# A change to a kernel

A Trainium2 kernel in raw Bass for eight cores. Each change is traced through the code before it is run; then its result is given, and at the end why.

## The inputs

From the reference program:

~~~python
kernel_name = 'mk_seq_postln_d1_jaxref_2048_d12554'
def setup_inputs(seed: int = 0):
    np.random.seed(seed)
    _w = jnp.asarray
    def _L0_attn_setup():
        import jax, jax.numpy as jnp
        import numpy as np
        B, S, H = (4, 2048, 2048)
        key = jax.random.key(seed)
        k1, k2, k3 = jax.random.split(key, 3)
        xav_qkv = float(np.sqrt(6.0 / (H + 3 * H)))
        xav_out = float(np.sqrt(6.0 / (H + H)))
        return {'hidden_states': jax.random.normal(k1, (B, S, H), dtype=jnp.float32), 'w_qkv': jax.random.uniform(k2, (3 * H, H), minval=-xav_qkv, maxval=xav_qkv, dtype=jnp.float32), 'b_qkv': jnp.zeros((3 * H,), dtype=jnp.float32), 'w_out': jax.random.uniform(k3, (H, H), minval=-xav_out, maxval=xav_out, dtype=jnp.float32), 'b_out': jnp.zeros((H,), dtype=jnp.float32)}
    _L0_attn_in = _L0_attn_setup()
    def _L0_ffn_setup():
        import jax, jax.numpy as jnp
        import numpy as np
        BLOCK = 64
        def dequant4bit(q, scale):
            return (q.astype(jnp.float32) - 7.5) * jnp.repeat(scale, BLOCK, axis=1)
        key = jax.random.key(seed)
        ks = jax.random.split(key, 11)
        B, S, D, H, R = (4, 2048, 2048, 8192, 16)
        return {'x1': jax.random.normal(ks[0], (B, S, D), jnp.float32), 'w_up_q': jax.random.randint(ks[1], (H, D), 0, 16, dtype=jnp.int32), 'w_up_scale': jax.random.uniform(ks[2], (H, D // BLOCK), jnp.float32) * 0.02, 'b_up': jax.random.normal(ks[3], (H,), jnp.float32) * 0.01, 'w_up_lora_a': jax.random.normal(ks[4], (D, R), jnp.float32) * 0.02, 'w_up_lora_b': jax.random.normal(ks[5], (R, H), jnp.float32) * 0.02, 'w_down_q': jax.random.randint(ks[6], (D, H), 0, 16, dtype=jnp.int32), 'w_down_scale': jax.random.uniform(ks[7], (D, H // BLOCK), jnp.float32) * 0.02, 'b_down': jax.random.normal(ks[8], (D,), jnp.float32) * 0.01, 'w_down_lora_a': jax.random.normal(ks[9], (H, R), jnp.float32) * 0.02, 'w_down_lora_b': jax.random.normal(ks[10], (R, D), jnp.float32) * 0.02}
    _L0_ffn_in = _L0_ffn_setup()
    _d = {
        "L0_attn_hidden_states": _L0_attn_in["hidden_states"],
        "L0_attn_w_qkv": _L0_attn_in["w_qkv"],
        "L0_attn_b_qkv": _L0_attn_in["b_qkv"],
        "L0_attn_w_out": _L0_attn_in["w_out"],
        "L0_attn_b_out": _L0_attn_in["b_out"],
        "L0_ffn_w_up_q": _L0_ffn_in["w_up_q"],
        "L0_ffn_w_up_scale": _L0_ffn_in["w_up_scale"],
        "L0_ffn_b_up": _L0_ffn_in["b_up"],
        "L0_ffn_w_up_lora_a": _L0_ffn_in["w_up_lora_a"],
        "L0_ffn_w_up_lora_b": _L0_ffn_in["w_up_lora_b"],
        "L0_ffn_w_down_q": _L0_ffn_in["w_down_q"],
        "L0_ffn_w_down_scale": _L0_ffn_in["w_down_scale"],
        "L0_ffn_b_down": _L0_ffn_in["b_down"],
        "L0_ffn_w_down_lora_a": _L0_ffn_in["w_down_lora_a"],
        "L0_ffn_w_down_lora_b": _L0_ffn_in["w_down_lora_b"],
    }
    _x0 = _d["L0_attn_hidden_states"]
    _d["L0_attn_hidden_states"] = jax.random.normal(jax.random.fold_in(jax.random.key(seed), 1), (4, 2048, 2048), dtype=_x0.dtype)
    del _x0
    return _d
~~~

## The kernel

This version passes the check below. Parts that the changes do not touch are left out, as marked.

~~~python
import contextlib
import numpy as np
import concourse.bass as bass
import concourse.mybir as mybir
from concourse.bass_utils import run_bass_kernel_spmd
F32 = mybir.dt.float32
BF16 = mybir.dt.bfloat16
I8 = mybir.dt.int8
AF = mybir.ActivationFunctionType
ALU = mybir.AluOpType
AX = mybir.AxisListType
EPS = 1e-5
D, T, TO, FF, R = 2048, 2048, 1024, 8192, 16
DC = D // 128
NT = TO // 128
RSQH = float(1.0 / np.sqrt(D))
NGRP = 4
SCRATCH = 4096
def build_program():
    nc = bass.Bass("TRN2", target_bir_lowering=False, dynamic_dma_scratch_size=SCRATCH)
    dram = nc.dram_tensor
    xq = dram("xq", [4, 128, 4, TO], F32, kind="ExternalInput")
    xo = dram("xo", [4, 128, 4, TO], F32, kind="ExternalInput")
    xk = dram("xk", [8, 128, DC, 2, 128], F32, kind="ExternalInput")
    xr = dram("xr", [NT, 128, D], F32, kind="ExternalInput")
# ... lines 26 to 30 left out
    bo = dram("bo", [1, D], F32, kind="ExternalInput")
# ... lines 32 to 42 left out
    LIMIT = 224960
    ARENA = nc.bump_sbuf(LIMIT)[0]
    SIZES = {F32: 4, BF16: 2, I8: 1}
    A0, B0, C0, D0, L0 = 0, 65536, 131072, 163840, 196608
    def at(name, shape, dtype, off):
        cols = int(np.prod(shape[1:]))
        assert off % 32 == 0 and off + cols * SIZES[dtype] <= LIMIT, name
        return nc.alloc_sbuf_tensor_at(name, shape, dtype, offset=ARENA + off)
# ... lines 51 to 54 left out
    s_z = [at(f"s_z{i}", [128, D], F32, A0 + 8192 * i if i < 5 else B0 + 8192 * (i - 5)) for i in range(NT)]
# ... lines 56 to 79 left out
    s_w0 = at("s_w0", [128, 4, 512], F32, C0 + 16384)
    s_wq = at("s_wq", [128, 2, 4, 4, 512], BF16, D0)
    s_g = at("s_g", [128, DC, TO], BF16, D0)
    s_px = at("s_px", [128, DC, TO], BF16, D0)
    s_x1t = at("s_x1t", [128, NT, 4, DC, 32], BF16, D0)
    s_wd = [[at(f"s_wd{db}{hf}", [128, 8, 512], BF16, off) for hf, off in enumerate(offs)]
            for db, offs in enumerate(((A0 + 40960, A0 + 49152), (A0 + 57344, B0 + 57344),
                                       (D0, D0 + 8192), (D0 + 16384, D0 + 24576)))]
    s_ss = at("s_ss", [128, 2, 4, 8, 128], BF16, L0)
    s_u = at("s_u", [128, 2, 2, 512], F32, L0 + 16384)
    s_p = at("s_p", [128, 2, T], BF16, L0 + 16384)
    s_ca = [at("s_ca0", [128, 512], F32, L0 + 24576), at("s_ca1", [128, 512], F32, B0 + 32768)]
    s_bo = at("s_bo", [128, D], F32, L0 + 8192)
    s_wu = at("s_wu", [128, 4, DC, 128], BF16, L0)
    s_q8u = at("s_q8u", [128, 2, DC, 128], I8, L0 + 16384)
    s_su = at("s_su", [128, 2, 128], F32, L0 + 20480)
    s_adn = at("s_adn", [128, 64, 32], BF16, L0 + 21504)
    M0 = L0 + 26624
    s_bqkv = at("s_bqkv", [128, 3 * DC], F32, M0)
    s_bup = at("s_bup", [128, 64], F32, M0 + 192)
    s_one = at("s_one", [128, 1], F32, M0 + 448)
    s_eps = at("s_eps", [128, 1], F32, M0 + 480)
    s_c = at("s_c", [128, 16], F32, M0 + 512)
    s_mx = at("s_mx", [128, 2, 4], F32, M0 + 576)
    s_sm = at("s_sm", [128, 2, 4], F32, M0 + 608)
    s_m1 = at("s_m1", [128, 2, 8], F32, M0 + 640)
    s_bn = at("s_bn", [128, NT, 4, 6], F32, M0 + 704)
    s_mv = at("s_mv", [128, NT, 8], F32, M0 + 1472)
    def quads(ahead):
        out = []
        for x in range(0, 8, 2):
            if x == 0 or x > ahead:
                for n in range(x, max(x + 2, ahead + 2) if x == 0 else x + 2):
                    out += [(n, 1), (n, 2)]
            out += [(x, 6), (x, 5), (x + 1, 6), (x + 1, 5), (x, 7), (x, 3), (x + 1, 7), (x + 1, 3), (x, 4), (x + 1, 4)]
        return out
    G, PX, CT = 0, 1, 2
    orders = [quads(0), quads(2), quads(0)]
    done = [{k: 56 * s + n + 1 for n, k in enumerate(orders[s])} for s in range(3)]
    pt_c = s_pt[:, :, :, :, :].rearrange("p n a c j -> p c (n a) j")
    tp_c = [s_tp[:, k].rearrange("p n a c j -> p c (n a) j") for k in range(3)]
    x1_c = s_x1t[:, :, :, :, :].rearrange("p n a c j -> p c (n a) j")
    g_n = s_g[:, :, :].rearrange("p c (n q) -> p c n q", q=128)
    px_n = s_px[:, :, :].rearrange("p c (n q) -> p c n q", q=128)
    ct_n = s_ct[:, :, :, :].rearrange("p n c q -> p c n q")
    NDMA = 4
    with contextlib.ExitStack() as stack:
        en = stack.enter_context
        pb = [en(nc.psum_tensor(f"pb{i}", [128, 512], F32)) for i in range(8)]
        def S(name):
            return en(nc.semaphore(name))
        def SS(name, n):
            return [S(f"{name}{i}") for i in range(n)]
        d_bias, d_bup = S("d_bias"), S("d_bup")
        d_x0, d_xp = SS("d_x0_", 4), [None] + SS("d_xp", 3)
        d_w0, d_wq = SS("d_w0_", 4), [[None] + SS("d_wq0_", 3)] + [SS(f"d_wq{g}_", 4) for g in range(1, 4)]
        d_wkv, d_xo, d_xk = SS("d_wkv", 8), SS("d_xo", 4), SS("d_xk", 8)
        d_wo = SS("d_wo", 8)
        d_pt, d_xr, d_x1t = SS("d_pt", NDMA), SS("d_xr", NT), SS("d_x1t", NDMA)
        v_tp, v_pt, a_pt, v_tx, v_xc, a_xc, a_x1b = (S(n) for n in ("v_tp", "v_pt", "a_pt", "v_tx", "v_xc", "a_xc", "a_x1b"))
        d_bo, d_bd, d_adn, d_aup, d_bupl, d_bdnl = (S(n) for n in ("d_bo", "d_bd", "d_adn", "d_aup", "d_bupl", "d_bdnl"))
        v_nrm0, v_bns = S("v_nrm0"), S("v_bns")
        d_q8u, d_su = SS("d_q8u", 2), SS("d_su", 2)
        d_q8d, d_sd = SS("d_q8d", 3), SS("d_sd", 2)
        d_y = SS("d_y", 2)
        v_const, v_x0, a_w0 = S("v_const"), S("v_x0"), S("a_w0")
        p_q, a_q, v_q = S("p_q"), S("a_q"), S("v_q")
        v_cacc, p_c, v_c = S("v_cacc"), S("p_c"), S("v_c")
        p_st = S("p_st")
        a_p1, a_p6, a_p5, a_c21 = S("a_p1"), S("a_p6"), S("a_p5"), S("a_c21")
        v_c11, v_c22, v_c12 = S("v_c11"), S("v_c22"), S("v_c12")
        v_s1, v_s2, v_s3, v_s4, v_tt = S("v_s1"), S("v_s2"), S("v_s3"), S("v_s4"), S("v_tt")
        p_s, v_mx, v_sm, a_exp, v_nrm = S("p_s"), S("v_mx"), S("v_sm"), S("a_exp"), S("v_nrm")
        g_bo, p_o, v_z, v_bn, a_std, v_ln, v_x1b, a_x1 = (S(n) for n in ("g_bo", "p_o", "v_z", "v_bn", "a_std", "v_ln", "v_x1b", "a_x1"))
        p_t1, a_t1, v_wu, p_wu, p_up, a_up = (S(n) for n in ("p_t1", "a_t1", "v_wu", "p_wu", "p_up", "a_up"))
        v_bd, v_wd, p_t2, v_t2, p_dn, v_dn = (S(n) for n in ("v_bd", "v_wd", "p_t2", "v_t2", "p_dn", "v_dn"))
        v_bn2, a_std2, v_ln2, v_y, a_y = (S(n) for n in ("v_bn2", "a_std2", "v_ln2", "v_y", "a_y"))
        LAST = NGRP - 1
        def last_order():
            out = [(i, db) for i in range(4) for db in (0, 1)]
            out += [(i, db) for i in range(4) for db in (2, 3)]
            return out + [(i, db) for i in range(4, NT) for db in range(4)]
        def wait_pt(e, tiles):
            for n in tiles:
                if n < NDMA:
                    e.wait_ge(d_pt[n], 256)
                else:
                    e.wait_ge(v_pt, 8 * (n - NDMA + 1))
                    e.wait_ge(a_pt, 8 * (n - NDMA + 1))
        def wait_x1(e, tiles):
            for n in tiles:
                if n < NDMA:
                    e.wait_ge(d_x1t[n], 256)
                else:
                    e.wait_ge(v_xc, 8 * (n - NDMA + 1))
                    e.wait_ge(a_xc, 8 * (n - NDMA + 1))
        def gpsimd_prog(e):
            e.wait_ge(d_w0[0], 16)
            for n in range(1, 4):
                e.dma_start(s_wq[:, 0, n, :, :], wq[0, n, :, :, :]).then_inc(d_wq[0][n], 16)
            for g in range(1, 4):
                e.dma_start(s_xq[:, 4 * g:4 * g + 4, :], xq[g, :, :, :]).then_inc(d_xp[g], 16)
                for n in range(4):
                    if g >= 2:
                        e.wait_ge(p_q, 32 * (g - 2) + 8 * (n + 1))
                    e.dma_start(s_wq[:, g % 2, n, :, :], wq[g, n, :, :, :]).then_inc(d_wq[g][n], 16)
            for j in range(4):
                e.dma_start(s_wk[j][:, :, :, :], wk[j, :, :, :, :]).then_inc(d_wkv[j], 16)
            e.wait_ge(v_q, 96)
            for j in range(4, 8):
                e.dma_start(s_wk[j][:, :, :, :], wk[j, :, :, :, :]).then_inc(d_wkv[j], 16)
            for j in range(4):
                e.wait_ge(p_st, done[G][(j // 2 * 2 + 1, 4)])
                e.wait_ge(v_s4, j // 2 * 2 + 2)
                e.dma_start(s_xo[:, 4 * j:4 * j + 4, :], xo[j, :, :, :]).then_inc(d_xo[j], 16)
            e.wait_ge(p_st, 56)
            for j in range(4):
                e.dma_start(s_xk[j][:, :, :, :], xk[j, :, :, :, :]).then_inc(d_xk[j], 16)
            e.wait_ge(p_s, 32)
            for j in range(5, 8):
                e.dma_start(s_xk[j][:, :, :, :], xk[j, :, :, :, :]).then_inc(d_xk[j], 16)
            wait_pt(e, range(NT))
            e.dma_start(s_xk[4][:, :, :, :], xk[4, :, :, :, :]).then_inc(d_xk[4], 16)
            for j in range(4):
                e.dma_start(s_wv[j][:, :, :, :], wv[j, :, :, :, :]).then_inc(d_wkv[j], 16)
            e.wait_ge(p_st, 112)
            for j in (0, 1, 2, 3, 4):
                e.dma_start(s_wo0[:, 2 * j:2 * j + 2, :], wo[j, :, :, :]).then_inc(d_wo[j], 16)
            for j in (4, 5):
                e.wait_ge(p_st, done[CT][(1, 4)])
                e.dma_start(s_wv[j - 4][:, :, :, :], wv[j, :, :, :, :]).then_inc(d_wkv[j], 16)
            for j in (5, 6):
                e.dma_start(s_wo1[:, 2 * j - 10:2 * j - 8, :], wo[j, :, :, :]).then_inc(d_wo[j], 16)
            for j in (6, 7):
                e.wait_ge(p_st, done[CT][(3, 4)])
                e.dma_start(s_wv[j - 4][:, :, :, :], wv[j, :, :, :, :]).then_inc(d_wkv[j], 16)
            e.dma_start(s_wo1[:, 4:6, :], wo[7, :, :, :]).then_inc(d_wo[7], 16)
            e.wait_ge(p_st, 168)
            e.wait_ge(d_bo, 16)
            e.dma_start(s_adn[:, :, :], adn[:, :, :]).then_inc(d_adn, 16)
            for i in range(NT):
                e.wait_ge(d_xr[i], 16)
                e.tensor_add(s_z[i][:, :], s_z[i][:, :], s_bo[:, :]).then_inc(g_bo, 1)
            wait_x1(e, range(0, 2))
            e.dma_start(s_aup[:, :, :], aup[:, :, :]).then_inc(d_aup, 16)
            wait_x1(e, range(2, 6))
            e.dma_start(s_bdnl[:, :], bdnl[:, :]).then_inc(d_bdnl, 16)
            wait_x1(e, range(6, NT))
            e.dma_start(s_bupl[:, :, :], bupl[:, :, :]).then_inc(d_bupl, 16)
        def load_up(e, u):
            if u >= 2:
                e.wait_ge(v_wu, u - 1)
            e.dma_start(s_q8u[:, u % 2, :, :], upq[u, :, :].rearrange("p (c m) -> p c m", m=128)).then_inc(d_q8u[u % 2], 16)
            e.dma_start(s_su[:, u % 2, :], ups[u, :, :]).then_inc(d_su[u % 2], 16)
        def load_dn(e, n):
# ... lines 235 to 244 left out
                e.wait_ge(v_wd, n - 2)
            e.dma_start(s_q8d[:, n % 3, :, :], dnq[g, db, hf, :, :].rearrange("p (c m) -> p c m", m=512)).then_inc(d_q8d[n % 3], 16)
        def sync_prog(e):
            for c in range(4):
                e.dma_start(s_x0[:, c, :], xq[0, :, c, :]).then_inc(d_x0[c], 16)
            e.dma_start(s_bqkv[:, :], bqkv[:, :]).then_inc(d_bias, 16)
            e.dma_start(s_bup[:, :], bup[:, :]).then_inc(d_bup, 16)
            for n in range(NDMA):
                e.wait_ge(v_tp, n + 1)
                for a in range(4):
                    for m in range(4):
                        e.dma_start(s_pt[32 * m:32 * m + 32, n, a], s_pu[32 * a:32 * a + 32, n % 2, m]).then_inc(d_pt[n], 16)
            for i in (4, 0, 1):
                if i == 4:
                    e.wait_ge(p_s, 32)
                else:
                    e.wait_ge(p_st, done[CT][(5, 4)])
                e.dma_start(s_z[i][:, :], xr[i, :, :]).then_inc(d_xr[i], 16)
            e.wait_ge(p_st, done[CT][(7, 3)])
            e.wait_ge(v_c12, 24)
            e.wait_ge(v_c22, 24)
            e.dma_start(s_bo[:, :], bo[0:1, :].to_broadcast([128, D])).then_inc(d_bo, 16)
            e.wait_ge(p_st, 168)
            for i in (2, 3, 5, 6, 7):
                e.dma_start(s_z[i][:, :], xr[i, :, :]).then_inc(d_xr[i], 16)
            load_up(e, 0)
            load_up(e, 1)
            load_up(e, 2)
            load_up(e, 3)
            for i in range(NDMA):
                e.wait_ge(v_tx, i + 1)
                for a in range(4):
                    for m in range(4):
                        e.dma_start(s_x1t[32 * m:32 * m + 32, i, a], s_xu[i][32 * a:32 * a + 32, m]).then_inc(d_x1t[i], 16)
            wait_x1(e, range(2, 4))
            e.dma_start(s_bd[:, :], bd[0:1, :].to_broadcast([128, D])).then_inc(d_bd, 16)
            n = 0
            for g in range(NGRP):
                for q in range(4):
                    k = (0, 1, 1, 2)[q] if g == 0 else 1
                    for _ in range(k):
                        load_dn(e, n)
                        n += 1
                    if 4 * g + q + 1 < 16:
# ... lines 289 to 293 left out
            for m, i in enumerate(range(NT)):
                e.wait_ge(v_y, i + 1)
                e.dma_start(y[i * 128:i * 128 + 128, 0:1024], s_z[i][:, 0:1024]).then_inc(d_y[0], 16)
                e.wait_ge(a_y, i + 1)
                e.dma_start(y[i * 128:i * 128 + 128, 1024:2048], s_z[i][:, 1024:2048]).then_inc(d_y[1], 16)
            e.wait_ge(d_y[0], 16 * NT)
            e.wait_ge(d_y[1], 16 * NT)
        def quads_pe(e, s, w, d_w, act, tt):
            half = (slice(0, 16), slice(16, 32)) if s == PX else (slice(0, 512), slice(512, 1024))
            for x, p in orders[s]:
# ... lines 304 to 306 left out
                if p == 1:
                    e.wait_ge(d_w[x], 32 if s == CT else 16)
                    if x >= 4:
                        e.wait_ge(a_c21, k - 3)
# ... lines 311 to 318 left out
                elif p == 2:
                    if x >= 4:
                        e.wait_ge(v_c12, k - 3)
                    elif s == G:
                        e.wait_ge(v_q, 96 - 3 + x)
                    elif s == PX:
                        e.wait_ge(a_exp, 29 + x)
                    else:
                        e.wait_ge(v_c12, 8 + 5 + x)
                        e.wait_ge(a_c21, 16)
                    out, lhs, rhs = cb, wx[:, 8:16, 0, :], act[:, 8:16, half[0]]
# ... lines 330 to 348 left out
                else:
                    e.wait_ge(v_c22, k + 1)
                    if x == 0:
                        e.wait_ge(v_tt, (4, 20, 28)[s])
                    out, lhs, rhs = a, wx[:, 8:16, 1, :], tt[3]
                for c in range(8):
# ... lines 355 to 360 left out
                    mm = e.matmul(out[:, :], lhs[:, c, :], rhs[:, c], start=(c == 0 and p in (1, 2, 5)),
                                  stop=(c == 7), skip_group_check=True)
                mm.then_inc(p_st, 1)
        def tensor_prog(e):
            for c in range(4):
# ... lines 366 to 390 left out
            for n in range(NT):
                if n == 1:
                    e.wait_ge(v_cacc, 2 * DC)
                    e.wait_ge(v_const, 2)
                    e.wait_ge(v_c12, 8)
                    for i in range(NT):
                        mm = e.matmul(pb[7][:, i:i + 1], s_ca[i // 4][:, i % 4 * 128:i % 4 * 128 + 128], s_one[:, 0:1],
                                      start=True, stop=True)
                    mm.then_inc(p_c, 1)
                for kb in range(4):
                    k = 4 * n + kb
                    if k < 8:
                        if k < 4:
                            e.wait_ge(a_c21, 5 + k)
                        else:
                            e.wait_ge(v_c12, 1 + k)
                        if k == 7:
                            e.wait_ge(v_c, 2)
                    else:
                        e.wait_ge(a_exp, k - 7)
                    for c in range(DC):
# ... lines 412 to 417 left out
                        if n == 4 and kb == 0 and c == 0:
                            e.wait_ge(v_c12, 8)
                            e.wait_ge(v_c22, 8)
                        s_x = s_xq if kb < 2 else s_xo
                        mm = e.matmul(pb[k % 8][:, :], s_g[:, c, n * 128:n * 128 + 128],
# ... lines 423 to 449 left out
            for g in range(NGRP):
                for Q in range(4 * g, 4 * g + 4):
                    for b in range(2):
# ... lines 453 to 455 left out
                        for j in range(4):
# ... lines 457 to 459 left out
                            if Q == 0:
                                e.wait_ge(v_z, 24 + bank + 1)
                                if b == 1 and j < 2:
                                    e.wait_ge(a_t1, j + 1)
# ... lines 464 to 472 left out
                        if k == 0:
                            e.wait_ge(d_aup, 16)
                            for bb in range(2):
                                e.wait_ge(v_z, 28 + bb + 1)
                                if bb == 1:
                                    wait_x1(e, range(4, NT))
# ... lines 479 to 482 left out
                                mm.then_inc(p_t1, 1)
                            e.wait_ge(d_bupl, 16)
                            e.wait_ge(a_t1, 1)
                        for j in range(4):
# ... lines 487 to 489 left out
                def low_rank_in():
                    e.wait_ge(a_up, 32 * g + 32)
                    for b in range(2):
                        for s in range(4):
                            for j in range(4):
                                c = 4 * s + j
                                mm = e.matmul(pb[6 + b][32 * j:32 * j + 32, :], s_adn[:, 16 * g + c, :],
                                              s_x2[:, c, b * 512:b * 512 + 512], start=(s == 0), stop=(s == 3),
                                              tile_position=(0, 32 * j))
                        mm.then_inc(p_t2, 1)
                order = last_order() if g == LAST else [(i, db) for db in range(4) for i in range(NT)]
                for n, (i, db) in enumerate(order):
# ... lines 502 to 519 left out
                    if n == 2:
                        e.wait_ge(d_bdnl, 16)
                        e.wait_ge(v_t2, 2 * NGRP)
                    for m in range(3) if n == 2 else range(n, n + 1 if n > 2 else n):
# ... lines 524 to 526 left out
        def quads_act(e, s, dest):
            if s == CT:
                e.wait_ge(d_bias, 16)
            for x, p in orders[s]:
# ... lines 531 to 533 left out
                if p in (2, 3, 7):
                    continue
                e.wait_ge(p_st, done[s][(x, p)])
                if p == 1:
                    if s == PX and x < 2:
# ... lines 539 to 541 left out
                    if x >= 2 and not (s == PX and x < 4):
                        e.wait_ge(v_c22, k - 1)
                    if s > 0 and x < 2 and s != PX:
                        e.wait_ge(v_c22, k - 1)
                    sem, out, src, row = a_p1, u15, a, x
                elif p == 6:
                    if x >= 2 or s == CT:
                        e.wait_ge(v_c12, k - 1)
                    sem, out, src, row = a_p6, u2, a, x
                elif p == 5:
                    e.wait_ge(v_c11, k + 3 if s == PX and x < 2 else k + 1)
                    sem, out, src, row = a_p5, u15, cb, 8 + x
                else:
# ... lines 555 to 561 left out
        def copy_p(e, n):
            e.wait_ge(v_tp, n + 1)
            for a in range(2, 4):
                for m in range(4):
                    e.activation(s_pt[32 * m:32 * m + 32, n, a], s_pu[32 * a:32 * a + 32, n % 2, m], AF.Copy).then_inc(a_pt, 1)
        def copy_x1(e, n):
            e.wait_ge(v_tx, n + 1)
            for a in range(2, 4):
                for m in range(4):
                    e.activation(s_x1t[32 * m:32 * m + 32, n, a], s_xu[n][32 * a:32 * a + 32, m], AF.Copy).then_inc(a_xc, 1)
        def scalar_prog(e):
            for c in range(4):
# ... lines 574 to 577 left out
            for t in range(32):
                e.wait_ge(p_q, t + 1)
                e.activation(s_qacc[:, t, :], pb[t % 8][:, :], AF.Copy).then_inc(a_q, 1)
            quads_act(e, G, g_n)
            for n in range(NT):
# ... lines 583 to 587 left out
                p_v = s_p[:, n % 2, :].rearrange("p (m c i) -> p c m i", m=4, i=32)
                for kb in range(4):
                    e.activation(p_v[:, 4 * kb:4 * kb + 4], pb[(4 * n + kb) % 8][:, :].rearrange("p (c m i) -> p c m i", m=4, i=32), AF.Exp,
                                 bias=s_m1[:, n % 2, 2:3], scale=RSQH,
                                 accum_out=s_sm[:, n % 2, kb:kb + 1]).then_inc(a_exp, 1)
            copy_p(e, NT - 1)
            quads_act(e, PX, px_n)
            quads_act(e, CT, ct_n)
            e.wait_ge(v_const, 2)
            for i in range(NT):
                e.wait_ge(v_bn, 5 * i + 5)
                e.activation(s_mv[:, i, 2:3], s_mv[:, i, 1:2], AF.Sqrt, bias=s_eps[:, 0:1]).then_inc(a_std, 1)
                if i < NT - 1:
                    e.wait_ge(v_ln, 2 * i + 2)
                    e.activation(s_x1b[:, i, :].rearrange("p (m c k) -> p c m k", m=4, k=32),
                                 s_z[i][:, :].rearrange("p (c m k) -> p c m k", m=4, k=32), AF.Identity,
                                 bias=s_mv[:, i, 4:5], scale=s_mv[:, i, 3:4]).then_inc(a_x1b, 1)
                    e.wait_ge(a_x1b, i + 1)
                else:
                    e.wait_ge(v_x1b, 1)
                if i >= NDMA:
                    copy_x1(e, i)
                e.activation(s_z[i][:, :], s_z[i][:, :], AF.Identity, bias=s_mv[:, i, 4:5],
                             scale=s_mv[:, i, 3:4]).then_inc(a_x1, 1)
            e.wait_ge(d_bup, 16)
            for b in range(2):
                e.wait_ge(p_t1, b + 1)
                e.activation(s_t1[:, b * 512:b * 512 + 512], pb[4 + b][:, :], AF.Copy).then_inc(a_t1, 1)
            for g in range(NGRP):
                for Q in range(4 * g, 4 * g + 4):
                    for b in range(2):
                        k = 2 * Q + b
                        for j in range(4):
# ... lines 621 to 626 left out
            for i in range(NT):
                e.wait_ge(v_bn2, 5 * i + 5)
                e.activation(s_mv[:, i, 2:3], s_mv[:, i, 1:2], AF.Sqrt, bias=s_eps[:, 0:1]).then_inc(a_std2, 1)
                e.wait_ge(v_ln2, 2 * i + 2)
                e.activation(s_z[i][:, 1024:2048], s_z[i][:, 1024:2048], AF.Identity, bias=s_mv[:, i, 4:5],
                             scale=s_mv[:, i, 3:4]).then_inc(a_y, 1)
        def sums_w(e, s, x0, w, d_w):
            k = 8 * s + x0
            if x0 > 0:
                e.wait_ge(p_st, done[s][(x0 - 1, 3)])
            elif s > 0:
                e.wait_ge(p_st, done[s - 1][(7, 3)])
            for x in (x0, x0 + 1):
                wx, ss = w[x % len(w)], s_ss[:, x % 2]
                e.wait_ge(d_w[x], 32 if s == CT else 16)
                e.tensor_add(ss[:, 0], wx[:, 0:8, 1, :], wx[:, 8:16, 1, :]).then_inc(v_s1, 1)
                e.wait_ge(v_s1, 8 * s + x + 1)
                e.tensor_sub(ss[:, 1], ss[:, 0], wx[:, 0:8, 0, :]).then_inc(v_s2, 1)
            for x in (x0, x0 + 1):
                wx, ss = w[x % len(w)], s_ss[:, x % 2]
                e.tensor_sub(ss[:, 2], wx[:, 0:8, 0, :], wx[:, 0:8, 1, :]).then_inc(v_s3, 1)
            for x in (x0, x0 + 1):
                wx, ss = w[x % len(w)], s_ss[:, x % 2]
                e.wait_ge(v_s2, 8 * s + x + 1)
                e.tensor_sub(ss[:, 3], wx[:, 8:16, 0, :], ss[:, 1]).then_inc(v_s4, 1)
        def sums_t(e, k, act, c0, c1, t1, t2, t3):
            lo, hi = slice(0, 512), slice(512, 1024)
            e.tensor_sub(t3[:, c0:c1], act[:, 8 + c0:8 + c1, hi], act[:, c0:c1, hi]).then_inc(v_tt, 1)
            e.wait_ge(v_tt, k + 1)
            e.tensor_add(t2[:, c0:c1], t3[:, c0:c1], act[:, c0:c1, lo]).then_inc(v_tt, 1)
            e.tensor_sub(t1[:, c0:c1], act[:, c0:c1, hi], act[:, c0:c1, lo]).then_inc(v_tt, 1)
        def sum_t4(e, k, act, c0, c1, t2, t4):
            e.wait_ge(v_tt, k + 2)
            e.tensor_sub(t4[:, c0:c1], act[:, 8 + c0:8 + c1, 0:512], t2[:, c0:c1]).then_inc(v_tt, 1)
# ... lines 661 to 673 left out
        def sums_px(e, k, c0, c1):
            e.wait_ge(a_c21, 8 + c1)
            e.wait_ge(v_c12, 8 + c1)
            e.wait_ge(v_c22, 8 + c1)
            sums_t(e, k, s_px, c0, c1, s_px[:, 0:8, 512:1024], s_tx[:, 0], s_tx[:, 1])
            sum_t4(e, k, s_px, c0, c1, s_tx[:, 0], s_tx[:, 2])
        def quads_dve(e, s, dest, w, d_w):
            for x, p in orders[s]:
                a, cb = (pb[n + x % 4][:, :].rearrange("p (n q) -> p n q", q=128) for n in (0, 4))
                u15, u2 = (s_u[:, x % 2, h, :].rearrange("p (n q) -> p n q", q=128) for h in range(2))
                k = 8 * s + x
                if p == 2:
                    e.wait_ge(p_st, done[s][(x, 2)])
                    e.wait_ge(a_p1, k + 1)
                    e.tensor_add(dest[:, x, 0:4], cb, u15).then_inc(v_c11, 1)
                    if s == G and x == 1:
                        sum_t4(e, 0, s_q, 0, 8, s_tq[:, 1], s_tq[:, 3])
                    if s == G and x in (2, 3, 6, 7):
                        bk_rows(e, x // 4, 8 * (x % 2))
                    if s == PX and x == 7:
                        sums_px(e, 20, 0, 6)
                elif p == 7:
                    e.wait_ge(p_st, done[s][(x, 7)])
                    e.wait_ge(a_p5, k + 1)
                    e.tensor_add(dest[:, 8 + x, 4:8], a, u15).then_inc(v_c22, 1)
                elif p == 3:
                    e.wait_ge(p_st, done[s][(x, 3)])
                    e.wait_ge(a_p6, k + 1)
                    e.tensor_add(dest[:, x, 4:8], cb, u2).then_inc(v_c12, 1)
                    if x % 2 == 1 and x < 7:
                        sums_w(e, s, x + 1, w, d_w)
        def bk_rows(e, b, m0):
            ca = s_ca[b]
            for m in range(m0, m0 + 8):
                q = s_q[:, m, b * 512:b * 512 + 512]
                if m == 0:
                    if b == 1:
                        e.wait_ge(p_st, done[G][(5, 4)])
                    e.tensor_scalar_mul(ca[:, :], q, s_bqkv[:, DC:DC + 1]).then_inc(v_cacc, 1)
                else:
                    e.wait_ge(v_cacc, DC * b + m)
                    e.scalar_tensor_tensor(ca[:, :], q, s_bqkv[:, DC + m:DC + m + 1], ca[:, :],
                                           ALU.mult, ALU.add).then_inc(v_cacc, 1)
        def vector_prog(e):
# ... lines 718 to 722 left out
            for n in range(32, 128):
# ... lines 724 to 729 left out
                if n < 96:
                    e.tensor_add(s_qacc[:, t, :], pb[t % 8][:, :], s_qacc[:, t, :]).then_inc(v_q, 1)
                else:
                    if n == 96:
# ... lines 734 to 742 left out
            for n in range(NT):
                h = n % 2
                for kb in range(4):
                    e.wait_ge(p_s, 4 * n + kb + 1)
                    e.reduce_max(s_mx[:, h, kb:kb + 1], pb[(4 * n + kb) % 8][:, :], AX.X).then_inc(v_mx, 1)
                if n == 0:
                    e.wait_ge(p_c, 1)
                    e.tensor_copy(s_c[:, 0:8], pb[7][:, 0:8]).then_inc(v_c, 1)
                    e.wait_ge(v_c, 1)
                    e.tensor_scalar_mul(s_c[:, 8:16], s_c[:, 0:8], RSQH).then_inc(v_c, 1)
# ... lines 753 to 774 left out
                if n >= NDMA:
                    e.wait_ge(v_tp, n + 1)
                    for a in range(2):
                        for m in range(4):
                            e.tensor_copy(s_pt[32 * m:32 * m + 32, n, a], s_pu[32 * a:32 * a + 32, h, m]).then_inc(v_pt, 1)
                if n == 3:
                    sums_w(e, PX, 0, s_xk, d_xk)
            sums_p(e, NT - 1)
            quads_dve(e, PX, px_n, s_xk, d_xk)
            sums_w(e, CT, 0, s_wv, d_wkv)
            sums_px(e, 24, 6, 8)
            quads_dve(e, CT, ct_n, s_wv, d_wkv)
            def deq_up(u):
                e.wait_ge(d_q8u[u % 2], 16 * (u // 2 + 1))
                e.wait_ge(d_su[u % 2], 16 * (u // 2 + 1))
                if u < 2:
                    e.wait_ge(p_st, 168)
                elif u < 4:
                    e.wait_ge(g_bo, NT)
                else:
                    e.wait_ge(p_wu, u - 3)
                e.scalar_tensor_tensor(s_wu[:, u % 4, :, :], s_q8u[:, u % 2, :, :], 7.5,
                                       s_su[:, u % 2:u % 2 + 1, :].to_broadcast([128, DC, 128]),
                                       ALU.subtract, ALU.mult).then_inc(v_wu, 1)
            def deq_dn(n):
                g, db, hf = n // 8, (n // 2) % 4, n % 2
                s = n // 2
                e.wait_ge(d_q8d[n % 3], 16 * (n // 3 + 1))
                e.wait_ge(d_sd[s % 2], 16 * (s // 2 + 1))
                if g == LAST and db >= 2:
                    e.wait_ge(p_up, 128)
                elif s >= 2:
                    e.wait_ge(p_dn, 8 * (s - 1))
                else:
                    e.wait_ge(p_o, 32)
                s_w = s_wd[db if g == LAST else db % 2]
                e.scalar_tensor_tensor(s_w[hf][:, :, :], s_q8d[:, n % 3, :, :], 7.5,
                                       s_sd[:, s % 2:s % 2 + 1, :].to_broadcast([128, 8, 512]),
                                       ALU.subtract, ALU.mult).then_inc(v_wd, 1)
            def turn_x1(i):
                if i < NT - 1:
                    e.wait_ge(a_x1b, i + 1)
                else:
                    e.wait_ge(v_x1b, 1)
                    wait_x1(e, range(0, 1))
                e.transpose(s_xu[i][:, :, :, :].rearrange("p m c j -> p (m c j)"), s_x1b[:, i, :]).then_inc(v_tx, 1)
                if i >= NDMA:
                    e.wait_ge(v_tx, i + 1)
                    for a in range(2):
                        for m in range(4):
                            e.tensor_copy(s_x1t[32 * m:32 * m + 32, i, a], s_xu[i][32 * a:32 * a + 32, m]).then_inc(v_xc, 1)
            deq_up(0)
            deq_up(1)
            for i in range(NT):
                for j in range(4):
                    if i > 0 and j == 2:
                        turn_x1(i - 1)
                    if i in (4, 5) and j == 0:
                        deq_up(i - 2)
                    t = 4 * i + j
                    e.wait_ge(p_o, t + 1)
                    e.wait_ge(g_bo, i + 1)
                    e.tensor_add(s_z[i][:, j * 512:j * 512 + 512], pb[t % 8][:, :],
                                 s_z[i][:, j * 512:j * 512 + 512]).then_inc(v_z, 1)
                    e.wait_ge(v_z, t + 1)
                    e.bn_stats(s_bn[:, i, j, :], s_z[i][:, j * 512:j * 512 + 512]).then_inc(v_bn, 1)
                e.wait_ge(v_bn, 5 * i + 4)
                e.bn_aggr(s_mv[:, i, 0:2], s_bn[:, i, :, :].rearrange("p a b -> p (a b)")).then_inc(v_bn, 1)
                e.wait_ge(a_std, i + 1)
                e.reciprocal(s_mv[:, i, 3:4], s_mv[:, i, 2:3]).then_inc(v_ln, 1)
                e.wait_ge(v_ln, 2 * i + 1)
                e.tensor_scalar(s_mv[:, i, 4:5], s_mv[:, i, 0:1], s_mv[:, i, 3:4], -1.0,
                                ALU.mult, ALU.mult).then_inc(v_ln, 1)
            e.wait_ge(v_ln, 2 * NT)
            e.tensor_scalar(s_x1b[:, NT - 1, :].rearrange("p (m c k) -> p c m k", m=4, k=32),
                            s_z[NT - 1][:, :].rearrange("p (c m k) -> p c m k", m=4, k=32),
                            s_mv[:, NT - 1, 0:1], s_mv[:, NT - 1, 3:4], ALU.subtract, ALU.mult).then_inc(v_x1b, 1)
            turn_x1(NT - 1)
            def add_z(g, n, i, db):
                e.wait_ge(p_dn, 32 * g + n + 1)
                if g == 0:
                    e.wait_ge(v_bd, i + 1)
                else:
                    e.wait_ge(v_dn, 32 * g)
                z = s_z[i][:, db * 512:db * 512 + 512]
                e.tensor_add(z, pb[n % 8][:, :], z).then_inc(v_dn, 1)
            def low_rank_acc(g):
                for b in range(2):
                    e.wait_ge(p_t2, 2 * g + b + 1)
                    t2a = s_t2a[:, b * 512:b * 512 + 512]
                    if g == 0:
                        e.tensor_copy(t2a, pb[6 + b][:, :]).then_inc(v_t2, 1)
                    elif g < LAST:
                        e.wait_ge(v_t2, 2 * g)
                        e.tensor_add(t2a, pb[6 + b][:, :], t2a).then_inc(v_t2, 1)
                    else:
                        e.wait_ge(v_t2, 2 * g)
                        e.tensor_add(s_t2[:, b * 512:b * 512 + 512], pb[6 + b][:, :], t2a).then_inc(v_t2, 1)
            n = 0
            for g in range(NGRP):
                for q in range(4):
                    if g == 0 and q == 0:
                        e.wait_ge(d_bd, 16)
                        for i in range(NT):
                            e.wait_ge(a_x1, i + 1)
                            e.tensor_add(s_z[i][:, :], s_z[i][:, :], s_bd[:, :]).then_inc(v_bd, 1)
                    k = (0, 1, 1, 2)[q] if g == 0 else 1
                    for _ in range(k):
# ... lines 883 to 897 left out
                else:
# ... lines 899 to 901 left out
                    for m, (i, db) in enumerate(last_order()):
# ... lines 903 to 907 left out
                        e.wait_ge(v_dn, 32 * g + m + 1)
                        e.bn_stats(s_bn[:, i, db, :], s_z[i][:, db * 512:db * 512 + 512]).then_inc(v_bns, 1)
                        if db == 3:
                            e.wait_ge(v_bns, m + 1)
                            e.bn_aggr(s_mv[:, i, 0:2],
                                      s_bn[:, i, :, :].rearrange("p a b -> p (a b)")).then_inc(v_bn2, 5)
                            e.wait_ge(a_std2, i + 1)
                            e.reciprocal(s_mv[:, i, 3:4], s_mv[:, i, 2:3]).then_inc(v_ln2, 1)
                            e.wait_ge(v_ln2, 2 * i + 1)
                            e.tensor_scalar(s_mv[:, i, 4:5], s_mv[:, i, 0:1], s_mv[:, i, 3:4], -1.0,
# ... lines 918 to 928 left out
def own_first(a, half):
    return a if half == 0 else np.concatenate([a[TO:], a[:TO]], axis=0)
def panels(w):
    return np.ascontiguousarray(w.reshape(DC, 128, 2, 8, 128).transpose(3, 1, 0, 2, 4))
def core_inputs(x_b, half):
    c = np.ascontiguousarray
    xp = own_first(x_b, half)
    xT = xp.T.reshape(4, 4, 128, T)
    return {
        "xq": c(xT[:, :, :, :TO].transpose(0, 2, 1, 3)),
        "xo": c(xT[:, :, :, TO:].transpose(0, 2, 1, 3)),
        "xk": panels(xp),
        "xr": c(xp[:TO].reshape(NT, 128, 128, DC).transpose(0, 1, 3, 2).reshape(NT, 128, D)),
    }
# ... lines 943 to 946 left out
    def f(a):
        return np.asarray(a, dtype=f32)
    def feats(a):
        return a.reshape(a.shape[:-1] + (128, DC)).swapaxes(-1, -2).reshape(a.shape)
# ... lines 951 to 989 left out
def kernel(L0_attn_hidden_states, L0_attn_w_qkv, L0_attn_b_qkv, L0_attn_w_out,
# ... lines 991 to 995 left out
    B = x.shape[0]
# ... lines 997 to 1016 left out
~~~

## The check

Each version is built for the chip and then run in the instruction-level simulator with its race detector on. The run must end, and the outputs must be finite and agree with the reference within bounds. A version can fail by a data race, a semaphore race, a deadlock, NaN or inf, wrong values, a read of memory that it has not written, or a refusal by the build. The simulator fills memory that was never written with NaN and refuses most reads of bytes that still belong to an earlier tile. The race detector takes semaphore waits and drains, with what follows from them, as order. Queue order serves between TensorE's matmuls and transposes, except in the row-tile case below; on another engine it does not order a compute instruction's write after an earlier compute instruction's read, whatever the distance. It also counts as data races, when nothing orders them, two engines on one PSUM bank and 32-partition quadrant, reads included; two matmuls from different row tiles of one tiling mode into one bank and quadrant; and two Pool instructions in which different Q7 cores both read or both write the same 16 partitions, the cores being counted from each operand's start partition. A wait on an engine's compute instruction covers its earlier compute instructions. Most reads of SBUF or PSUM bytes last written under another tensor's name are refused, padding included.

## Change 1, to the kernel above

~~~diff
--- before.py
+++ after.py
@@ -89,7 +89,7 @@
     s_u = at("s_u", [128, 2, 2, 512], F32, L0 + 16384)
     s_p = at("s_p", [128, 2, T], BF16, L0 + 16384)
     s_ca = [at("s_ca0", [128, 512], F32, L0 + 24576), at("s_ca1", [128, 512], F32, B0 + 32768)]
-    s_bo = at("s_bo", [128, D], F32, L0 + 8192)
+    s_bo = [at("s_bo0", [128, D], F32, A0 + 32768), at("s_bo1", [128, D], F32, D0 + 16384)]
     s_wu = at("s_wu", [128, 4, DC, 128], BF16, L0)
     s_q8u = at("s_q8u", [128, 2, DC, 128], I8, L0 + 16384)
     s_su = at("s_su", [128, 2, 128], F32, L0 + 20480)
@@ -122,7 +122,7 @@
     g_n = s_g[:, :, :].rearrange("p c (n q) -> p c n q", q=128)
     px_n = s_px[:, :, :].rearrange("p c (n q) -> p c n q", q=128)
     ct_n = s_ct[:, :, :, :].rearrange("p n c q -> p c n q")
-    NDMA = 4
+    NDMA, NDX = 4, 5
     with contextlib.ExitStack() as stack:
         en = stack.enter_context
         pb = [en(nc.psum_tensor(f"pb{i}", [128, 512], F32)) for i in range(8)]
@@ -135,7 +135,7 @@
         d_w0, d_wq = SS("d_w0_", 4), [[None] + SS("d_wq0_", 3)] + [SS(f"d_wq{g}_", 4) for g in range(1, 4)]
         d_wkv, d_xo, d_xk = SS("d_wkv", 8), SS("d_xo", 4), SS("d_xk", 8)
         d_wo = SS("d_wo", 8)
-        d_pt, d_xr, d_x1t = SS("d_pt", NDMA), SS("d_xr", NT), SS("d_x1t", NDMA)
+        d_pt, d_xr, d_x1t = SS("d_pt", NDMA), SS("d_xr", NT), SS("d_x1t", NDX)
         v_tp, v_pt, a_pt, v_tx, v_xc, a_xc, a_x1b = (S(n) for n in ("v_tp", "v_pt", "a_pt", "v_tx", "v_xc", "a_xc", "a_x1b"))
         d_bo, d_bd, d_adn, d_aup, d_bupl, d_bdnl = (S(n) for n in ("d_bo", "d_bd", "d_adn", "d_aup", "d_bupl", "d_bdnl"))
         v_nrm0, v_bns = S("v_nrm0"), S("v_bns")
@@ -150,7 +150,7 @@
         v_c11, v_c22, v_c12 = S("v_c11"), S("v_c22"), S("v_c12")
         v_s1, v_s2, v_s3, v_s4, v_tt = S("v_s1"), S("v_s2"), S("v_s3"), S("v_s4"), S("v_tt")
         p_s, v_mx, v_sm, a_exp, v_nrm = S("p_s"), S("v_mx"), S("v_sm"), S("a_exp"), S("v_nrm")
-        g_bo, p_o, v_z, v_bn, a_std, v_ln, v_x1b, a_x1 = (S(n) for n in ("g_bo", "p_o", "v_z", "v_bn", "a_std", "v_ln", "v_x1b", "a_x1"))
+        v_bo, p_o, v_z, v_bn, a_std, v_ln, v_x1b, a_x1 = (S(n) for n in ("v_bo", "p_o", "v_z", "v_bn", "a_std", "v_ln", "v_x1b", "a_x1"))
         p_t1, a_t1, v_wu, p_wu, p_up, a_up = (S(n) for n in ("p_t1", "a_t1", "v_wu", "p_wu", "p_up", "a_up"))
         v_bd, v_wd, p_t2, v_t2, p_dn, v_dn = (S(n) for n in ("v_bd", "v_wd", "p_t2", "v_t2", "p_dn", "v_dn"))
         v_bn2, a_std2, v_ln2, v_y, a_y = (S(n) for n in ("v_bn2", "a_std2", "v_ln2", "v_y", "a_y"))
@@ -168,11 +168,11 @@
                     e.wait_ge(a_pt, 8 * (n - NDMA + 1))
         def wait_x1(e, tiles):
             for n in tiles:
-                if n < NDMA:
+                if n < NDX:
                     e.wait_ge(d_x1t[n], 256)
                 else:
-                    e.wait_ge(v_xc, 8 * (n - NDMA + 1))
-                    e.wait_ge(a_xc, 8 * (n - NDMA + 1))
+                    e.wait_ge(v_xc, 8 * (n - NDX + 1))
+                    e.wait_ge(a_xc, 8 * (n - NDX + 1))
         def gpsimd_prog(e):
             e.wait_ge(d_w0[0], 16)
             for n in range(1, 4):
@@ -215,11 +215,9 @@
                 e.dma_start(s_wv[j - 4][:, :, :, :], wv[j, :, :, :, :]).then_inc(d_wkv[j], 16)
             e.dma_start(s_wo1[:, 4:6, :], wo[7, :, :, :]).then_inc(d_wo[7], 16)
             e.wait_ge(p_st, 168)
-            e.wait_ge(d_bo, 16)
+            e.wait_ge(v_c12, 24)
+            e.wait_ge(v_c22, 24)
             e.dma_start(s_adn[:, :, :], adn[:, :, :]).then_inc(d_adn, 16)
-            for i in range(NT):
-                e.wait_ge(d_xr[i], 16)
-                e.tensor_add(s_z[i][:, :], s_z[i][:, :], s_bo[:, :]).then_inc(g_bo, 1)
             wait_x1(e, range(0, 2))
             e.dma_start(s_aup[:, :, :], aup[:, :, :]).then_inc(d_aup, 16)
             wait_x1(e, range(2, 6))
@@ -254,25 +252,27 @@
                 for a in range(4):
                     for m in range(4):
                         e.dma_start(s_pt[32 * m:32 * m + 32, n, a], s_pu[32 * a:32 * a + 32, n % 2, m]).then_inc(d_pt[n], 16)
-            for i in (4, 0, 1):
-                if i == 4:
-                    e.wait_ge(p_s, 32)
-                else:
-                    e.wait_ge(p_st, done[CT][(5, 4)])
+            e.wait_ge(p_s, 32)
+            e.dma_start(s_bo[0][:, :], bo[0:1, :].to_broadcast([128, D])).then_inc(d_bo, 16)
+            e.wait_ge(p_st, done[CT][(5, 4)])
+            for i in (0, 1):
                 e.dma_start(s_z[i][:, :], xr[i, :, :]).then_inc(d_xr[i], 16)
-            e.wait_ge(p_st, done[CT][(7, 3)])
+            e.wait_ge(p_st, 168)
             e.wait_ge(v_c12, 24)
             e.wait_ge(v_c22, 24)
-            e.dma_start(s_bo[:, :], bo[0:1, :].to_broadcast([128, D])).then_inc(d_bo, 16)
-            e.wait_ge(p_st, 168)
-            for i in (2, 3, 5, 6, 7):
-                e.dma_start(s_z[i][:, :], xr[i, :, :]).then_inc(d_xr[i], 16)
             load_up(e, 0)
             load_up(e, 1)
+            e.dma_start(s_bo[1][:, :], bo[0:1, :].to_broadcast([128, D])).then_inc(d_bo, 16)
+            for i in (2, 3, 4, 5, 6, 7):
+                if i == 4:
+                    e.wait_ge(v_bo, 2)
+                e.dma_start(s_z[i][:, :], xr[i, :, :]).then_inc(d_xr[i], 16)
             load_up(e, 2)
             load_up(e, 3)
-            for i in range(NDMA):
+            for i in range(NDX):
                 e.wait_ge(v_tx, i + 1)
+                if i == 4:
+                    e.wait_ge(v_bo, NT)
                 for a in range(4):
                     for m in range(4):
                         e.dma_start(s_x1t[32 * m:32 * m + 32, i, a], s_xu[i][32 * a:32 * a + 32, m]).then_inc(d_x1t[i], 16)
@@ -597,6 +597,8 @@
             for i in range(NT):
                 e.wait_ge(v_bn, 5 * i + 5)
                 e.activation(s_mv[:, i, 2:3], s_mv[:, i, 1:2], AF.Sqrt, bias=s_eps[:, 0:1]).then_inc(a_std, 1)
+                if i > NDX:
+                    copy_x1(e, i - 1)
                 if i < NT - 1:
                     e.wait_ge(v_ln, 2 * i + 2)
                     e.activation(s_x1b[:, i, :].rearrange("p (m c k) -> p c m k", m=4, k=32),
@@ -605,7 +607,6 @@
                     e.wait_ge(a_x1b, i + 1)
                 else:
                     e.wait_ge(v_x1b, 1)
-                if i >= NDMA:
                     copy_x1(e, i)
                 e.activation(s_z[i][:, :], s_z[i][:, :], AF.Identity, bias=s_mv[:, i, 4:5],
                              scale=s_mv[:, i, 3:4]).then_inc(a_x1, 1)
@@ -784,13 +785,17 @@
             sums_w(e, CT, 0, s_wv, d_wkv)
             sums_px(e, 24, 6, 8)
             quads_dve(e, CT, ct_n, s_wv, d_wkv)
+            def add_bo(i):
+                e.wait_ge(d_bo, 16 if i < 2 else 32)
+                e.wait_ge(d_xr[i], 16)
+                e.tensor_add(s_z[i][:, :], s_z[i][:, :], s_bo[i > 1][:, :]).then_inc(v_bo, 1)
+            add_bo(0)
+            add_bo(1)
             def deq_up(u):
                 e.wait_ge(d_q8u[u % 2], 16 * (u // 2 + 1))
                 e.wait_ge(d_su[u % 2], 16 * (u // 2 + 1))
-                if u < 2:
+                if u < 4:
                     e.wait_ge(p_st, 168)
-                elif u < 4:
-                    e.wait_ge(g_bo, NT)
                 else:
                     e.wait_ge(p_wu, u - 3)
                 e.scalar_tensor_tensor(s_wu[:, u % 4, :, :], s_q8u[:, u % 2, :, :], 7.5,
@@ -818,33 +823,41 @@
                     e.wait_ge(v_x1b, 1)
                     wait_x1(e, range(0, 1))
                 e.transpose(s_xu[i][:, :, :, :].rearrange("p m c j -> p (m c j)"), s_x1b[:, i, :]).then_inc(v_tx, 1)
-                if i >= NDMA:
+                if i >= NDX:
                     e.wait_ge(v_tx, i + 1)
                     for a in range(2):
                         for m in range(4):
                             e.tensor_copy(s_x1t[32 * m:32 * m + 32, i, a], s_xu[i][32 * a:32 * a + 32, m]).then_inc(v_xc, 1)
-            deq_up(0)
-            deq_up(1)
-            for i in range(NT):
-                for j in range(4):
-                    if i > 0 and j == 2:
-                        turn_x1(i - 1)
-                    if i in (4, 5) and j == 0:
-                        deq_up(i - 2)
-                    t = 4 * i + j
-                    e.wait_ge(p_o, t + 1)
-                    e.wait_ge(g_bo, i + 1)
-                    e.tensor_add(s_z[i][:, j * 512:j * 512 + 512], pb[t % 8][:, :],
-                                 s_z[i][:, j * 512:j * 512 + 512]).then_inc(v_z, 1)
-                    e.wait_ge(v_z, t + 1)
-                    e.bn_stats(s_bn[:, i, j, :], s_z[i][:, j * 512:j * 512 + 512]).then_inc(v_bn, 1)
-                e.wait_ge(v_bn, 5 * i + 4)
-                e.bn_aggr(s_mv[:, i, 0:2], s_bn[:, i, :, :].rearrange("p a b -> p (a b)")).then_inc(v_bn, 1)
+            def norm_x1(i):
                 e.wait_ge(a_std, i + 1)
                 e.reciprocal(s_mv[:, i, 3:4], s_mv[:, i, 2:3]).then_inc(v_ln, 1)
                 e.wait_ge(v_ln, 2 * i + 1)
                 e.tensor_scalar(s_mv[:, i, 4:5], s_mv[:, i, 0:1], s_mv[:, i, 3:4], -1.0,
                                 ALU.mult, ALU.mult).then_inc(v_ln, 1)
+            deq_up(0)
+            deq_up(1)
+            for i in range(NT):
+                for j in range(4):
+                    t = 4 * i + j
+                    e.wait_ge(p_o, t + 1)
+                    e.wait_ge(v_bo, i + 1)
+                    e.tensor_add(s_z[i][:, j * 512:j * 512 + 512], pb[t % 8][:, :],
+                                 s_z[i][:, j * 512:j * 512 + 512]).then_inc(v_z, 1)
+                    if j == 0 and i > 0:
+                        norm_x1(i - 1)
+                    e.wait_ge(v_z, t + 1)
+                    e.bn_stats(s_bn[:, i, j, :], s_z[i][:, j * 512:j * 512 + 512]).then_inc(v_bn, 1)
+                e.wait_ge(v_bn, 5 * i + 4)
+                e.bn_aggr(s_mv[:, i, 0:2], s_bn[:, i, :, :].rearrange("p a b -> p (a b)")).then_inc(v_bn, 1)
+                if i > 0:
+                    turn_x1(i - 1)
+                if i < 4:
+                    add_bo(i + 2)
+                if i in (1, 2):
+                    deq_up(i + 1)
+                if i in (3, 4):
+                    add_bo(i + 3)
+            norm_x1(NT - 1)
             e.wait_ge(v_ln, 2 * NT)
             e.tensor_scalar(s_x1b[:, NT - 1, :].rearrange("p (m c k) -> p c m k", m=4, k=32),
                             s_z[NT - 1][:, :].rearrange("p (c m k) -> p c m k", m=4, k=32),
~~~

### Trace

1. The diff hunk by hunk.
- `s_bo` becomes two tensors of 8192 B: `s_bo0` at A0+32768 and `s_bo1` at D0+16384. It was one tensor at L0+8192.
- `NDX = 5` is added, `d_x1t` has five semaphores, and `g_bo` becomes `v_bo`.
- `wait_x1` counts from NDX.
- The Pool program loses `d_bo` and the eight adds, and gains waits on `v_c12` and `v_c22` of 24.
- The sync program issues bo into `s_bo[0]`, z0, z1, load_up 0 and 1, bo into `s_bo[1]`, z2 to z7 (with `v_bo` 2 before z4), load_up 2 and 3, then five tiles of x1 turns.
- ScalarE: `copy_x1(e, i - 1)` for i > 5, and `copy_x1(e, i)` for i = 7.
- VectorE: `add_bo`, `norm_x1`, a reordered loop, and `deq_up` waiting on `p_st` 168 for u < 4.

2. Is `s_bo0` placed on free bytes? `s_z[4]` is A0+8192*4 = A0+32768, the same 8192 B. The old code wrote z4 there after `p_s` 32, and `s_bo[0]` is now written after the same wait. z4 is loaded after `e.wait_ge(v_bo, 2)`, which is add_bo(0) and add_bo(1), the only two readers of `s_bo[0]` (`s_bo[i > 1]`). Closed, provided those adds wait for the load properly; see step 8.

3. Does `s_bo1` collide with the D0 tensors? It covers D0+16384 to D0+24576. `s_px` is 16*1024*2 = 32768 B, so it overlaps. The load follows `p_st` 168, thus all CT matmuls. VectorE's reads of `s_px` end with `v_tt` 28, for which TensorE waits in CT. `s_x1t` tiles are 4*16*32*2 = 4096 B, so tiles 4 and 5 lie on `s_bo1`.
Tile 4 is written by the sync DMA after `v_tx` 5 and `v_bo` 8, so after all readers. Tile 5 is written by VectorE in turn_x1(5) at trip 6, after `e.wait_ge(v_tx, i + 1)` with 6. That transpose follows add_bo(7) (end of trip 4) on VectorE, so the wait covers it. ScalarE's copy_x1(5) waits on the same 6. Closed.

4. Do the x1 counts agree? Tile 4 has 4*4 DMAs of 16, which is 256. Tiles 5, 6 and 7 give 8 each on `v_xc` (two a, four m) and 8 on `a_xc`, so `wait_x1` asks 8, 16, 24. ScalarE copies 5 at trip 6, 6 at trip 7 and 7 in the else branch. The counts match.

5. Can the reordered loop deadlock? Trip 0: ScalarE's sqrt 0 needs `v_bn` 5. VectorE in trip 1 adds j = 0, then norm_x1(0) waits for `a_std` 1, available. ScalarE then makes x1b 0 on `v_ln` 2, and turn_x1(0) at the end of trip 1 finds `a_x1b` 1.
Middle, i = 6: ScalarE does sqrt 6 after `v_bn` 35, then copy_x1(5) waits for `v_tx` 6. turn_x1(5) comes right after bn_aggr 6 and needs `a_x1b` 6 from ScalarE trip 5, which needed `v_ln` 12 from norm_x1(5) at j = 0. No cycle.
Last: sqrt 7, copy_x1(6) on `v_tx` 7 (turn_x1(6) after aggr 7), norm_x1(7) on `a_std` 8, x1b 7, turn_x1(7), copy_x1(7) on `v_tx` 8. It ends. Sync's `v_bo` 2 is met before deq_up(0), whose loads came earlier. load_up(2) needs `v_wu` 1 and load_up(3) needs `v_wu` 2, both before trip 0.

6. Does each z tile have its bias before use? add_bo order: 0 and 1 first, trip 0 adds 2, trip 1 adds 3, trip 2 adds 4, trip 3 adds 5 and 6, trip 4 adds 7. `v_bo` therefore counts tiles in order, and `v_bo >= i + 1` holds tile i. At trip 7 the count is 8. The operands are fp32 SBUF on VectorE, legal. Closed.

7. Do the dropped waits free `s_wu` and `s_adn` too early? `s_wu` slots 2 and 3 overlapped the old `s_bo`; now only `s_ss` lay there, read by TensorE up to `p_st` 168 and by VectorE before `v_s4`, which the matmuls depend on. `s_adn` at L0+21504 overlaps `s_u`; its last VectorE reads carry `v_c12` and `v_c22` of 24, for which Pool now waits directly. load_up(0) and load_up(1) follow the same waits on sync. Closed. `s_xu` and `s_x1b` addresses are in left-out lines.

8. Is `d_bo` sound with two loads? The increments are
`e.dma_start(s_bo[0][:, :], ...).then_inc(d_bo, 16)` and `e.dma_start(s_bo[1][:, :], ...).then_inc(d_bo, 16)`. The reader is `e.wait_ge(d_bo, 16 if i < 2 else 32)`.
For i >= 2, 32 needs both in full. For i = 0 and 1, 16 is meant to be the first load. Is anything between the two issues a wait for the first load's completion? Sync waits `p_st` done[CT][(5, 4)], issues z0 and z1, waits `p_st` 168, `v_c12` 24, `v_c22` 24, and runs load_up(0) and load_up(1), which have no wait for u < 2. None of these comes after an instruction that waited on `d_bo`: Pool's wait is removed, and VectorE's first one is in add_bo(0), after quads_dve of CT. The second load does not wait for `v_bo` 1 either; `v_bo` 2 stands before z4, after it.
So both loads may be outstanding when add_bo(0) waits at 16. The Trainium skill's DMA page states that completion is not FIFO per issuing engine, and that two DMAs in flight on one semaphore let the later one's engine increments fill the earlier one's count. The long distance between the issues is time, not order.

9. Do the other shared DMA semaphores differ? `d_q8u[u % 2]` with 16*(u//2+1) has load_up(u) behind `v_wu` u-1, whose dequantisation waited for the earlier load. That is a completion order. `d_x1t` and `d_y` are waited on only at their full totals. `d_bo` alone has an intermediate count with a later increment free to arrive. Taken by itself, the `d_bo` wait leaves add_bo(0)'s read of `s_bo[0]` unordered after its load.

10. Weighing: addresses, counts and the VectorE/ScalarE handshake close. The fault is the `d_bo` wait at 16, which increments from either of two unordered loads can meet. It is present on every schedule as a missing order, though in simulated time the first load probably finishes much earlier, so values would likely be right. The forecast is that the race detector reports a semaphore race on `d_bo`.

Verdict before the run: it fails with a semaphore race (chance of passing: 10 in 100).

### Result

The version failed with a semaphore race.

~~~text
SemaphoreRace: SP (I-337) increments semaphore 180:d_bo from 16 to 32 and is not ordered after DVE (I-10164)'s wait for it >= 16, which can be met by SP (I-326) (incremented it to 16) and also by this update: on hardware the wait may pass after either.
~~~

## Trying a fix

Step 8 found this fault: I-337 is SP's second bias load, raising `d_bo` from 16 to 32, I-326 its first, and I-10164 DVE's wait in `add_bo(0)`. A repair can order the second increment after the first; an SP wait does so without another semaphore.

~~~diff
--- before.py
+++ after.py
@@ -263,4 +263,5 @@
             load_up(e, 0)
             load_up(e, 1)
+            e.wait_ge(d_bo, 16)
             e.dma_start(s_bo[1][:, :], bo[0:1, :].to_broadcast([128, D])).then_inc(d_bo, 16)
             for i in (2, 3, 4, 5, 6, 7):
~~~

The second load is issued only once `d_bo` holds 16, which the first load alone can then supply, so `add_bo(0)` reads landed data. The new wait cannot deadlock: the first load needs only `p_s` 32 and stands earlier in the same program. Counts and space stay as they are. The remaining risk is a second fault behind this one, chiefly the reuse of `s_xu[4]`, whose address and some later readers are not printed. Chance of passing: 85 in 100.

The patched version passed the check.

The pass confirms that waiting for the first load closes the semaphore race, and that no second fault stood behind it in the simulator; the patched version was not run on a chip. The patch cures the fault. It gives up the overlap of the two bias loads, and holds sync's later loads until the first has landed. Moving `e.wait_ge(v_bo, 2)` above the second load would also order it, behind both adds; that variant was not run.

## Why change 1 failed

The rule for two DMAs that raise one semaphore is that an increment which a `wait_ge` did not count must be ordered after that wait, or after the increments that it counted. The message reports that the second load's increment met neither condition, and the Trainium skill's DMA page gives the reason on hardware: with two DMAs in flight on one semaphore, the later one's engine completions can fill the earlier one's count. In the kernel before the change `d_bo` counted one load and its only printed wait was for 16.

On a chip the wait for `d_bo` in `add_bo(0)` could by itself pass with bytes of `s_bo[0]` that have not landed. How likely that is at this distance between the issues: not run.

The trace in hindsight. Step 8 decided it, and it holds: it set the intermediate count against two loads and found no wait for the first load's completion between them. The patched version differs from the failing one only in one wait on `d_bo`, so the addresses, counts and turn order of steps 2 to 7 raised no fault in the simulator with that wait in place. Step 7 set aside the addresses of `s_xu` and `s_x1b`, which are in left-out lines; the pass covers them there. Step 10's guess that the values would likely be right without the repair was not run.

To carry over. When two DMAs raise the same semaphore and a reader waits for the first one's count, check that the second is ordered after the first's completion or after that wait. Either order is enough; with neither, the intermediate count does not prove that the first load landed.
